# A change to a kernel

A Trainium2 kernel in Tile for eight cores. Each change is traced through the code before it is run; then its result is given, and at the end why.

## The inputs

From the reference program:

~~~python
kernel_name = 'mk_conv_seq_d1_conv_nhwc512_d904c1'
_drawn_inputs = setup_float32
def setup_float32(seed: int = 0):
    np.random.seed(seed)
    _w = jnp.asarray
    def _rec_inputs():
        import jax
        import jax.numpy as jnp
        _gk = jax.random.key(0)
        x = 7.22e-05 + 1 * jax.random.normal(jax.random.fold_in(_gk, 1), (16, 32, 32, 512), jnp.float32)
        return x
    x = _rec_inputs()
    def _L0_conv_setup():
        import jax, jax.numpy as jnp
        import numpy as np
        N_HEADS = 8
        GROUPS = 32
        EPS = 1e-06
        def _group_norm(x, scale, bias):
            B, T, C = x.shape
            xg = x.reshape(B, T, GROUPS, C // GROUPS)
            mean = xg.mean(axis=(1, 3), keepdims=True)
            var = xg.var(axis=(1, 3), keepdims=True)
            xg = (xg - mean) * jax.lax.rsqrt(var + EPS)
            return xg.reshape(B, T, C) * scale + bias
        def _qkv_attention(qkv):
            bs, length, width = qkv.shape
            ch = width // (3 * N_HEADS)
            q, k, v = jnp.split(qkv, 3, axis=-1)
            scale = 1.0 / np.sqrt(np.sqrt(ch))
            q = (q * scale).reshape(bs * N_HEADS, length, ch)
            k = (k * scale).reshape(bs * N_HEADS, length, ch)
            v = v.reshape(bs * N_HEADS, length, ch)
            weight = jnp.einsum('btc,bsc->bts', q, k)
            weight = jax.nn.softmax(weight.astype(jnp.float32), axis=-1).astype(qkv.dtype)
            a = jnp.einsum('bts,bsc->btc', weight, v)
            return a.reshape(bs, length, -1)
        key = jax.random.key(0)
        ks = jax.random.split(key, 4)
        B, H, W, C = (16, 32, 32, 512)
        x = jax.random.normal(ks[0], (B, H, W, C), dtype=jnp.float32)
        norm_scale = jnp.ones((C,), dtype=jnp.float32)
        norm_bias = jnp.zeros((C,), dtype=jnp.float32)
        qkv_w = jax.random.normal(ks[1], (C, 3 * C), dtype=jnp.float32) / np.sqrt(C)
        qkv_b = jax.random.normal(ks[2], (3 * C,), dtype=jnp.float32) * 0.02
        proj_w = jax.random.normal(ks[3], (C, C), dtype=jnp.float32) / np.sqrt(C)
        proj_b = jnp.zeros((C,), dtype=jnp.float32)
        return {'x': x, 'norm_scale': norm_scale, 'norm_bias': norm_bias, 'qkv_w': qkv_w, 'qkv_b': qkv_b, 'proj_w': proj_w, 'proj_b': proj_b}
    _L0_conv_all = _L0_conv_setup()
    _L0_conv_in = {k: v for k, v in _L0_conv_all.items() if k in ('norm_scale', 'norm_bias', 'qkv_w', 'qkv_b', 'proj_w', 'proj_b', )}
    del _L0_conv_all
    return {
        "x": x,
        "L0_conv_norm_scale": _L0_conv_in["norm_scale"],
        "L0_conv_norm_bias": _L0_conv_in["norm_bias"],
        "L0_conv_qkv_w": _L0_conv_in["qkv_w"],
        "L0_conv_qkv_b": _L0_conv_in["qkv_b"],
        "L0_conv_proj_w": _L0_conv_in["proj_w"],
        "L0_conv_proj_b": _L0_conv_in["proj_b"],
    }
def setup_float32(seed=0):
    import zlib
    import numpy as np
    out = dict(_drawn_inputs(seed))
    spreads = {'L0_conv_norm_scale': (1.0, 0.6),
     'L0_conv_norm_bias': (0.0, 0.1),
     'L0_conv_proj_b': (0.0, 0.1)}
    factors = {'L0_conv_qkv_b': 8.0}
    for name, (base, spread) in spreads.items():
        noise = np.random.default_rng([zlib.crc32(name.encode()), seed]).standard_normal(out[name].shape)
        drawn = base * np.exp(spread * noise) if base else spread * noise
        out[name] = jnp.asarray(drawn.astype(out[name].dtype))
    for name, factor in factors.items():
        out[name] = (out[name] * factor).astype(out[name].dtype)
    return out
def setup_inputs():
    return {k: jnp.asarray(v).astype(jnp.bfloat16) for k, v in setup_float32(0).items()}
~~~

## The kernel

This version passes the check below.

~~~python
import contextlib
import concourse.bass as bass
from concourse import mybir
from concourse.kernels.custom_comms.operand import get_peer_info
from concourse.libnrt import PhysicalAddress, ArmIdentity
BF = mybir.dt.bfloat16
F32 = mybir.dt.float32
ALU = mybir.AluOpType
ACTF = mybir.ActivationFunctionType
ENG = mybir.EngineType
Z_MIN, Z_MAX = 1e-20, 1e20
NH = 16
GP = 3
VW = 66
def input_shard_spec():
    return {"x": (("core_a", "core_b", "hbm"), None, None, None)}
def kernel(tc, ins, outs):
    nc = tc.nc
    x = ins["x"].rearrange("b h w c -> (b h w) c")
    out = outs[0].rearrange("b h w c -> (b h w) c")
    gam, bet = ins["L0_conv_norm_scale"], ins["L0_conv_norm_bias"]
    qkv_w, qkv_b = ins["L0_conv_qkv_w"], ins["L0_conv_qkv_b"]
    proj_w, proj_b = ins["L0_conv_proj_w"], ins["L0_conv_proj_b"]
    stage = nc.dram_tensor("stage", [8, NH - 1, 128, 512], BF)
    stage_l = nc.dram_tensor("stage_l", [8, 2, 128, 256], BF)
    with tc.sbuf_pool(name="const", bufs=1) as cp, \
         contextlib.ExitStack() as ps_stack:
        wp = ps_stack.enter_context(tc.sbuf_pool(name="work", bufs=3))
        psS = ps_stack.enter_context(tc.psum_pool(name="psS", bufs=3))
        psF = ps_stack.enter_context(tc.psum_pool(name="psF", bufs=2))
        x_sb = [cp.tile([128, 4, 512], BF, name=f"x{i}") for i in range(4)]
        xb_all = cp.tile([128, NH, 512], BF, name="xb_all")
        xb = [xb_all[:, h] for h in range(NH)]
        wq = cp.tile([128, 4, 1536], BF, name="wq")
        wpj = cp.tile([128, 4, 512], BF, name="wpj")
        prow = cp.tile([16, 128], BF, name="prow")
        prm = cp.tile([128, 16], F32, name="prm")
        mhalf = cp.tile([128, 4], F32, name="mhalf")
        ident = cp.tile([128, 128], BF, name="ident")
        ones = cp.tile([128, 2], BF, name="ones")
        junk = cp.tile([128, 2], F32, name="junk")
        warm = cp.tile([128, 512], BF, name="warm")
        gavg = [cp.tile([128, 128], F32, name=f"gavg{b}") for b in range(2)]
        vb = cp.tile([128, 512], BF, name="vb")
        pb = cp.tile([128, 512], BF, name="pb")
        xT = [cp.tile([128, 4, 1024], BF, name=f"xT{b}") for b in range(2)]
        q_all = cp.tile([128, NH, 8, 128], BF, name="q_all")
        qd = [q_all[:, h] for h in range(NH)]
        k_all = cp.tile([128, NH, 4, 128], BF, name="k_all")
        kT = [k_all[:, h] for h in range(NH)]
        v_all = cp.tile([128, NH, 8, VW], BF, name="v_all")
        v = [v_all[:, h] for h in range(NH)]
        o = [cp.tile([128, 512], BF, name=f"o{h}") for h in range(NH - 1)]
        o_l = [cp.tile([128, 256], BF, name=f"ol{c}") for c in range(2)]
        rz = cp.tile([128, 2 * NH, 4], F32, name="rz")
        mv = [cp.tile([128, 4, 2], F32, name=f"mv{b}") for b in range(2)]
        ab = [cp.tile([128, 2, 4], F32, name=f"ab{b}") for b in range(2)]
        zok = cp.tile([128, 8 * NH], F32, name="zok")
        zcnt = cp.tile([128, 1], F32, name="zcnt")
        onesf = cp.tile([128, 128], F32, name="onesf")
        mine = cp.tile([16, 16], F32, name="mine")
        every = cp.tile([16, 8, 16], F32, name="every")
        flag = cp.tile([1, 1], F32, name="flag")
        flag_i = cp.tile([1, 1], mybir.dt.int32, name="flag_i")
        st1 = cp.tile([128, 4, 4, 6], F32, name="st1")
        xr = x.rearrange("(g t p) c -> g p t c", t=2, p=128)
        def load_x(eng, i):
            eng.dma_start(out=x_sb[i // 2][:, 2 * (i % 2):2 * (i % 2) + 2, :], in_=xr[i])
        wr = qkv_w.rearrange("(k p) n -> p k n", p=128)
        load_x(nc.sync, 0)
        load_x(nc.scalar, 1)
        nc.scalar.dma_start(out=prow[0:4, :], in_=gam.rearrange("(k p) -> k p", p=128))
        nc.scalar.dma_start(out=prow[4:8, :], in_=bet.rearrange("(k p) -> k p", p=128))
        nc.scalar.dma_start(out=prow[8:16, :], in_=qkv_b[0:1024].rearrange("(k p) -> k p", p=128))
        load_x(nc.sync, 2)
        load_x(nc.sync, 3)
        nc.sync.dma_start(out=wq[:, :, 0:512], in_=wr[:, :, 0:512])
        nc.sync.dma_start(out=wq[:, :, 512:1024], in_=wr[:, :, 512:1024])
        nc.sync.dma_start(out=wq[:, :, 1024:1536], in_=wr[:, :, 1024:1536])
        nc.sync.dma_start(out=vb[:], in_=qkv_b[1024:1536].partition_broadcast(128))
        nc.sync.dma_start(out=pb[:], in_=proj_b[:].partition_broadcast(128))
        nc.sync.dma_start(out=wpj[:], in_=proj_w.rearrange("(k p) n -> p k n", p=128))
        for i in range(4, 8):
            load_x(nc.sync, i)
        CY = 1.0 / 1.95
        class Clock:
            pe, act, dve = 0.0, 0.0, 0.0
            f_free = [0.0, 0.0]
            f_next = 0
            s_free = [0.0, 0.0, 0.0]
            s_next = 0
            rows = 128
        ck = Clock()
        def pe_run(cost, rows, after):
            ck.pe = max(ck.pe, after)
            if rows != ck.rows:
                ck.pe += 109
                ck.rows = rows
            ck.pe += cost
        def f_at():
            return ck.f_free[ck.f_next]
        def f_begin(after=0.0):
            ck.pe = max(ck.pe, after, f_at())
        def pe_step(cost):
            pe_run(cost, 128, 0.0)
        def f_end(dve_cost):
            ck.dve = max(ck.dve, ck.pe + 200) + dve_cost
            ck.f_free[ck.f_next] = ck.dve + 150
            ck.f_next ^= 1
            return ck.dve + 150
        def f_tile(shape, dt):
            return psF.tile(shape, dt, name="F", tag="F")
        def transpose_part(i):
            f_begin()
            ps = f_tile([128, 4, 128], BF)
            for k in range(4):
                nc.tensor.transpose(ps[:, k, :], x_sb[2 + i // 4][:, i % 4, k * 128:(k + 1) * 128], ident[:])
            pe_step(512 * CY)
            nc.vector.tensor_copy(xT[1][:, :, i * 128:(i + 1) * 128], ps[:])
            f_end(340)
            yield 263
        def stat_part(i):
            for k in range(2 * (i % 2), 2 * (i % 2) + 2):
                nc.vector.bn_stats(st1[:, k, i // 2, :], xT[1][:, k, (i // 2) * 256:(i // 2) * 256 + 256])
            ck.dve = max(ck.dve, ck.pe) + 660
            yield 20
        def var_of(mean, e2, var):
            nc.scalar.activation(var, mean, ACTF.Square)
            nc.vector.scalar_tensor_tensor(var, e2, 1e-6, var, ALU.add, ALU.subtract)
            nc.vector.tensor_scalar(var, var, 1e-6, None, ALU.max)
        def scale_offset(b, mg, rs):
            nc.vector.tensor_tensor(ab[b][:, 0, :], rs, prm[:, 0:4], ALU.mult)
            nc.vector.tensor_tensor(mg, mg, rs, ALU.mult)
            nc.vector.tensor_tensor(ab[b][:, 1, :], prm[:, 4:8], mg, ALU.subtract)
        def stat_end():
            for k in range(4):
                nc.vector.bn_aggr(mv[1][:, k, :], st1[:, k, :, :])
            m2 = wp.tile([128, 4], F32, name="m2")
            nc.vector.tensor_tensor(m2[:], mv[1][:, :, 0], mv[1][:, :, 0], ALU.mult)
            nc.vector.tensor_tensor(mv[1][:, :, 1], mv[1][:, :, 1], m2[:], ALU.add)
            ck.dve = max(ck.dve, ck.pe) + 1200
            stat_done.append(ck.dve + 200)
            yield 20
        stat_done = []
        def chain1():
            f_begin(stat_done[0])
            gp = f_tile([128, 4, 2], F32)
            nc.tensor.matmul(gp[:], gavg[1][:], mv[1][:], start=True, stop=True)
            gs = cp.tile([128, 4, 2], F32, name="gs1")
            mg = cp.tile([128, 4], F32, name="mg1")
            var = cp.tile([128, 4], F32, name="var1")
            nc.vector.tensor_copy(gs[:], gp[:])
            nc.vector.tensor_tensor(var[:], gs[:, :, 0], gs[:, :, 0], ALU.mult)
            nc.vector.scalar_tensor_tensor(var[:], gs[:, :, 1], 1e-6, var[:], ALU.add, ALU.subtract)
            nc.vector.tensor_scalar(var[:], var[:], 1e-6, None, ALU.max)
            nc.gpsimd.tensor_tensor(var[:], var[:], mhalf[:], ALU.pow)
            nc.vector.tensor_tensor(mg[:], gs[:, :, 0], prm[:, 0:4], ALU.mult)
            late.extend([mg, var])
            pe_step(300)
            f_end(700)
            ck.dve += 1000
            yield 300
        late = []
        def chain1_end():
            scale_offset(1, late[0][:], late[1][:])
            ck.dve += 500
            yield 20
        def normalise(b, k, t0, t1):
            nc.vector.tensor_scalar(xT[b][:, k, t0:t1], xT[b][:, k, t0:t1], ab[b][:, 0, k:k + 1],
                                    ab[b][:, 1, k:k + 1], ALU.mult, ALU.add)
            ck.dve = max(ck.dve, ck.pe) + 160 + (t1 - t0) * 0.3
        def normalise1(k):
            normalise(1, k, 0, 1024)
            yield 20
        def qk_tile(which, h):
            b, t0 = h // 8, (h % 8) * 128
            f_begin()
            ps = f_tile([128, 4, 128], F32)
            for j in range(4):
                col = which * 512 + j * 128
                for k in range(4):
                    nc.tensor.matmul(ps[:, j, :], wq[:, k, col:col + 128], xT[b][:, k, t0:t0 + 128],
                                     start=(j == 0 and k == 0), stop=(j == 3 and k == 3), skip_group_check=True)
                pe_step(512 * CY)
                if j < 3:
                    yield 263
            bias = prm[:, 8 + which * 4:12 + which * 4].unsqueeze(2)
            if which == 1:
                f_end(605)
                for j0, j1 in ((0, 1), (1, 4)) if h == 0 else ((0, 4),):
                    nc.vector.tensor_tensor(kT[h][:, j0:j1, :], ps[:, j0:j1, :],
                                            bias[:, j0:j1].to_broadcast([128, j1 - j0, 128]), ALU.add)
            else:
                q5 = qd[h][:].rearrange("p (j r) t -> p j r t", r=2)
                nc.vector.tensor_tensor(q5[:, :, 0, :], ps[:], bias.to_broadcast([128, 4, 128]), ALU.add)
                f_end(605)
                for d, s in ((64, 0), (0, 64)):
                    nc.vector.tensor_copy(q5[d:d + 64, :, 1, :], q5[s:s + 64, :, 0, :])
                    ck.dve += 210
            qk_done[h] = ck.dve + 150
            yield 263
        def v_tile(h):
            b, t0 = h // 8, (h % 8) * 128
            f_begin()
            ps = f_tile([128, 512], F32)
            for k in range(4):
                nc.tensor.matmul(ps[:], xT[b][:, k, t0:t0 + 128], wq[:, k, 1024:1536], start=(k == 0), stop=(k == 3))
                pe_step(512 * CY)
                if k < 3:
                    yield 263
            nc.vector.tensor_tensor(v[h][:, :, 0:64], ps[:].rearrange("p (a c) -> p a c", c=64),
                                    vb[:].rearrange("p (a c) -> p a c", c=64), ALU.add)
            v_done[h] = f_end(605)
            yield 263
        pt, exp_done, qk_done, v_done, last = {}, {}, {}, {}, {}
        def s_pair(p):
            hh, j = p // 4, p % 4
            h, th = hh // 2, hh % 2
            ps = psS.tile([128, 2, 512], F32, name="S", tag="S")
            for r in range(2):
                nc.tensor.matmul(ps[:, r, :], kT[h][64 * r:64 * r + 64, j, :],
                                 qd[h][64 * r:64 * r + 64, 4 * th:4 * th + 4, :], start=True, stop=True)
            if j == 0:
                pt[hh] = wp.tile([128, 4, 2, 512], BF, name="pt", bufs=4)
            nc.scalar.activation(pt[hh][:, j, :, :], ps[:], ACTF.Exp, scale=0.125)
            pe_run(512 * CY, 64, ck.s_free[ck.s_next])
            ck.act = max(ck.act, ck.pe + 200) + 905
            exp_done[p] = ck.s_free[ck.s_next] = ck.act + 150
            ck.s_next = (ck.s_next + 1) % 3
        a_t, aT_t = {}, {}
        tr_ready, pj_ready = {}, {}
        def av_at(hh, j=3):
            return max(exp_done[4 * hh + j], f_at(), v_done[hh // 2])
        def av_mm(ps, hh, j):
            h = hh // 2
            for r in range(2):
                for tt in range(4):
                    c = (tt ^ r) * 128
                    nc.tensor.matmul(ps[:, tt, 0:65], pt[hh][:, j, r, c:c + 128], v[h][:, 2 * j + r, 0:65],
                                     start=(j == 0 and r == 0 and tt == 0), stop=(j == 3 and r == 1 and tt == 3),
                                     skip_group_check=True)
        def av_norm(ps, hh):
            h, th = hh // 2, hh % 2
            if th == 0:
                a_t[h] = wp.tile([128, 8, 64], BF, name="a")
            nc.vector.reciprocal(rz[:, hh, :].unsqueeze(2), ps[:, :, 64:65])
            nc.vector.tensor_tensor(a_t[h][:, 4 * th:4 * th + 4, :], ps[:, :, 0:64],
                                    rz[:, hh, :].unsqueeze(2).to_broadcast([128, 4, 64]), ALU.mult)
        def av_half(hh):
            f_begin(av_at(hh))
            ps = f_tile([128, 4, 128], F32)
            for j in range(4):
                av_mm(ps, hh, j)
                pe_step(8 * 33.4)
                if j < 3:
                    yield 0
            av_norm(ps, hh)
            done = f_end(555)
            if hh % 2:
                tr_ready[hh // 2] = done
            yield 0
        def last_tr(th, ps):
            av = a_t[NH - 1][:].rearrange("p a c -> p (a c)")
            for k in range(2):
                nc.tensor.transpose(ps[:, k, :], av[:, (2 * th + k) * 128:(2 * th + k + 1) * 128], ident[:])
            last[th] = wp.tile([128, 2, 128], BF, name=f"aTl{th}", bufs=1)
            nc.vector.tensor_copy(last[th][:], ps[:])
        def last_pj(th, c, ps):
            for k in range(2):
                nc.tensor.matmul(ps[:], last[th][:, k, :], wpj[:, 2 * th + k, c * 256:c * 256 + 256],
                                 start=(th == 0 and k == 0), stop=(th == 1 and k == 1))
        def finish_last():
            last_tr(0, f_tile([128, 2, 128], BF))
            av = f_tile([128, 4, 128], F32)
            av_mm(av, 2 * NH - 1, 0)
            av_mm(av, 2 * NH - 1, 1)
            pj = [psS.tile([128, 256], F32, name=f"pj{c}", tag="S") for c in range(2)]
            for c in range(2):
                last_pj(0, c, pj[c])
            av_mm(av, 2 * NH - 1, 2)
            av_mm(av, 2 * NH - 1, 3)
            av_norm(av, 2 * NH - 1)
            rzf = rz[:].rearrange("p a b -> p (a b)")
            nc.vector.tensor_scalar(zok[:], rzf, Z_MIN, None, ALU.is_ge)
            nc.vector.scalar_tensor_tensor(zok[:], rzf, Z_MAX, zok[:], ALU.is_le, ALU.mult, accum_out=zcnt[:])
            last_tr(1, psS.tile([128, 2, 128], BF, name="trl", tag="S"))
            for c in range(2):
                last_pj(1, c, pj[c])
                nc.vector.tensor_tensor(o_l[c][:], pj[c][:], xb[NH - 1][:, c * 256:c * 256 + 256], ALU.add)
            cnt = f_tile([128, 16], F32)
            nc.tensor.matmul(cnt[:], onesf[:], zcnt[:].to_broadcast([128, 16]), start=True, stop=True)
            nc.vector.tensor_scalar(mine[:], cnt[0:16, :], 128.0 * 8 * NH - 0.5, None, ALU.is_ge)
        def tr_tile(h):
            f_begin(tr_ready[h])
            ps = f_tile([128, 4, 128], BF)
            av = a_t.pop(h)[:].rearrange("p a c -> p (a c)")
            for k in range(4):
                nc.tensor.transpose(ps[:, k, :], av[:, k * 128:(k + 1) * 128], ident[:])
            aT_t[h] = wp.tile([128, 4, 128], BF, name="aT")
            nc.vector.tensor_copy(aT_t[h][:], ps[:])
            pe_step(512 * CY)
            pj_ready[h] = f_end(340)
            yield 263
        def pj_tile(h):
            f_begin(pj_ready[h])
            ps = f_tile([128, 512], F32)
            at = aT_t.pop(h)
            for k in range(4):
                nc.tensor.matmul(ps[:], at[:, k, :], wpj[:, k, :], start=(k == 0), stop=(k == 3))
                pe_step(512 * CY)
                if k < 3:
                    yield 263
            nc.vector.tensor_tensor(o[h][:], ps[:], xb[h][:], ALU.add)
            f_end(605)
            yield 263
        def xb_tile(h):
            nc.gpsimd.tensor_tensor(xb[h][:], x_sb[h // 4][:, h % 4, :], pb[:], ALU.add)
        with tc.manual_schedule(engines={ENG.PE, ENG.Activation, ENG.DVE, ENG.Pool}):
            nc.vector.memset(warm[:], 0.0)
            nc.vector.memset(ones[:], 1.0)
            nc.scalar.activation(junk[:, 0:1], ones[:, 0:1], ACTF.Sqrt)
            nc.gpsimd.memset(ident[:], 1.0)
            nc.gpsimd.affine_select(out=ident[:], in_=ident[:], compare_op=ALU.is_equal, fill=0.0, base=0,
                                    pattern=[[-1, 128]], channel_multiplier=1)
            for b, n in ((0, 16 * 1024.0), (1, 16.0)):
                nc.gpsimd.memset(gavg[b][:], 1.0 / n)
                g3 = gavg[b][:].rearrange("p (a c) -> p a c", c=16)
                nc.gpsimd.affine_select(out=g3, in_=g3, compare_op=ALU.is_ge, fill=0.0, base=0,
                                        pattern=[[-16, 8], [0, 16]], channel_multiplier=1)
                nc.gpsimd.affine_select(out=g3, in_=g3, compare_op=ALU.is_ge, fill=0.0, base=15,
                                        pattern=[[16, 8], [0, 16]], channel_multiplier=-1)
            nc.gpsimd.memset(mhalf[:], -0.5)
            for h in range(8):
                nc.gpsimd.memset(v[h][:, :, 64:66], 1.0)
            wps = psF.tile([128, 512], F32, name="wps", tag="F")
            for i in range(5):
                nc.tensor.matmul(wps[:], warm[:, 0:128], warm[:], start=True, stop=True)
            prow_ps = f_tile([128, 16], BF)
            gram = psS.tile([128, 2, 512], F32, name="gram", tag="S")
            def gram_part(tb):
                for k in range(4):
                    xk = x_sb[tb // 4][:, tb % 4, k * 128:(k + 1) * 128]
                    nc.tensor.matmul(gram[:, 0, k * 128:(k + 1) * 128], xk, xk, start=(tb == 0 and k == 0),
                                     stop=(tb == 7 and k == 3), skip_group_check=True)
                    nc.tensor.matmul(gram[:, 1, k:k + 1], xk, ones[:, 0:1], start=(tb == 0 and k == 0),
                                     stop=(tb == 7 and k == 3), skip_group_check=True)
            def tr_x0_mm(i, ps):
                for t in range(2):
                    for k in range(4):
                        nc.tensor.transpose(ps[:, k, t * 128:(t + 1) * 128],
                                            x_sb[i // 2][:, 2 * (i % 2) + t, k * 128:(k + 1) * 128], ident[:])
            def tr_x0_copy(i, ps):
                nc.scalar.copy(xT[0][:, :, i * 256:(i + 1) * 256], ps[:])
            def tr_x0(i, ps):
                tr_x0_mm(i, ps)
                tr_x0_copy(i, ps)
            for tb in range(8):
                gram_part(tb)
            tr_x0(0, psS.tile([128, 4, 256], BF, name="tp0", tag="S"))
            tps = [psS.tile([128, 4, 256], BF, name="tp1", tag="S")]
            nc.tensor.transpose(prow_ps[:], prow[:], ident[0:16, 0:16])
            for i in (2, 3):
                tps.append(f_tile([128, 4, 256], BF))
            for i in range(1, 4):
                tr_x0_mm(i, tps[i - 1])
            dscr = wp.tile([128, 4, 128], BF, name="dscr")
            for k in range(4):
                nc.vector.scalar_tensor_tensor(dscr[:, k, :], gram[:, 0, k * 128:(k + 1) * 128], 1.0, ident[:],
                                               ALU.mult, ALU.mult, accum_out=mv[0][:, k, 1:2])
            nc.vector.tensor_copy(mv[0][:, :, 0], gram[:, 1, 0:4])
            nc.vector.tensor_copy(prm[:], prow_ps[:])
            gp = psS.tile([128, 4, 2], F32, name="gp", tag="S")
            nc.tensor.matmul(gp[:], gavg[0][:], mv[0][:], start=True, stop=True)
            tr_x0_copy(2, tps[1])
            wps = psS.tile([128, 512], F32, name="wps2", tag="S")
            for i in range(5):
                nc.tensor.matmul(wps[:], warm[:, 0:128], warm[:], start=True, stop=True)
            mg = cp.tile([128, 4], F32, name="mg0")
            var = cp.tile([128, 4], F32, name="var0")
            var_of(gp[:, :, 0], gp[:, :, 1], var[:])
            nc.vector.tensor_tensor(mg[:], gp[:, :, 0], prm[:, 0:4], ALU.mult)
            nc.scalar.activation(var[:], var[:], ACTF.Sqrt)
            tr_x0_copy(3, tps[2])
            nc.vector.reciprocal(var[:], var[:])
            scale_offset(0, mg[:], var[:])
            for k in range(3):
                normalise(0, k, 0, 128)
            nc.scalar.activation(xT[0][:, 3, 0:128], xT[0][:, 3, 0:128], ACTF.Identity,
                                 bias=ab[0][:, 1, 3:4], scale=ab[0][:, 0, 3:4])
            tr_x0_copy(1, tps[0])
            nc.scalar.activation(junk[:, 1:2], ones[:, 0:1], ACTF.Exp)
            for w in range(2):
                for _ in qk_tile(w, 0):
                    pass
            for k in range(4):
                normalise(0, k, 128, 1024)
            for f in range(0, 3):
                xb_tile(f)
            ck.pe = ck.act = 0.0
            ck.dve = 2000.0
            ck.f_free = [0.0, 0.0]
            qk_done[0] = 0.0
            fill = []
            for i in range(8):
                fill.append((10 + 3 * i, 263, transpose_part, (i,)))
                if i % 2:
                    for z in (0, 1):
                        fill.append((11 + 3 * i + z, 20, stat_part, (i - 1 + z,)))
            fill.append((35, 20, stat_end, ()))
            fill.append((38, 300, chain1, ()))
            fill.append((40, 20, chain1_end, ()))
            for k in range(4):
                fill.append((41 + k, 20, normalise1, (k,)))
            for h in range(NH):
                if h:
                    fill.append((h * 8 - 3, 1050, qk_tile, (0, h)))
                    fill.append((h * 8 - 1, 1050, qk_tile, (1, h)))
                fill.append((h * 8 + 4, 1050, v_tile, (h,)))
                if h < NH - 1:
                    early = 3 if h == NH - 2 else 0
                    fill.append(((h + 1) * 8 + 3 - early, 263, tr_tile, (h,)))
                    fill.append(((h + 1) * 8 + 6 - early, 1050, pj_tile, (h,)))
            fill.sort(key=lambda f: f[0])
            fill_xb = list(range(3, NH))
            chain_fns = (transpose_part, stat_part, stat_end, chain1, chain1_end, normalise1)
            def ready(f):
                chain = [g for g in fill if g[2] in chain_fns]
                if chain and (f[2] in chain_fns and f is not chain[0] or f[2] in (qk_tile, v_tile) and f[3][-1] >= 8):
                    return 1e18
                if f[2] is chain1:
                    return stat_done[0] if stat_done else 1e18
                if f[2] is tr_tile:
                    return tr_ready.get(f[3][0], 1e18)
                if f[2] is pj_tile:
                    return pj_ready.get(f[3][0], 1e18)
                return 0.0
            credit, avq, hh_next, p0, job = 0.0, [], 0, 0, None
            while p0 < 128 or job or avq and avq[0] < 2 * NH - 1 or fill:
                force = [f for f in fill if f[2] is qk_tile and f[3][1] * 8 <= p0 + GP - 1]
                s_at = None
                if p0 < 128 and not force and len(avq) <= 2 and (p0 + GP - 1) // 8 in qk_done or p0 >= 126 and p0 < 128:
                    s_at = max(ck.s_free[(ck.s_next + i) % 3] - 263 * i for i in range(GP))
                    s_at = max(s_at, qk_done[min(127, p0 + GP - 1) // 8])
                if s_at is not None and s_at <= ck.pe + 20 and credit <= 0:
                    what = 'S'
                elif job:
                    what = 'J'
                else:
                    av = None
                    if avq and avq[0] < 2 * NH - 1:
                        need = [f for f in fill if f[2] is v_tile and f[3][0] == avq[0] // 2]
                        if need:
                            force = force or need
                        else:
                            av = av_at(avq[0])
                    chain = [f for f in fill if f[2] in chain_fns]
                    if force and chain and force[0][3][-1] >= 8:
                        force = chain
                    cand = None
                    for f in force[:1] or fill:
                        if f[2] in (stat_part, stat_end, chain1_end, normalise1):
                            at = max(ck.pe, ck.dve - 700, ready(f))
                        else:
                            at = max(f_at(), ready(f))
                        if at < 1e17 and (cand is None or at < cand[0] - 1):
                            cand = (at, f)
                            if at <= ck.pe:
                                break
                    opts = []
                    if av is not None:
                        opts.append((max(av, ck.pe + 20), 0, 'A'))
                    if cand:
                        opts.append((max(cand[0], ck.pe + 20), 1 if credit > 0 or force else 3, 'F'))
                    if s_at is not None:
                        opts.append((max(s_at, ck.pe + 20), 2, 'S'))
                    what = min(opts)[2]
                    if what == 'A':
                        job = av_half(avq.pop(0))
                    elif what == 'F':
                        fill.remove(cand[1])
                        job = cand[1][2](*cand[1][3])
                if what != 'S':
                    cost = next(job, None)
                    if cost is None:
                        job = None
                    else:
                        credit -= cost
                    continue
                for p in range(p0, min(128, p0 + GP)):
                    s_pair(p)
                if fill_xb:
                    xb_tile(fill_xb.pop(0))
                if p0 == 3:
                    for h in range(8, NH):
                        nc.gpsimd.memset(v[h][:, :, 64:66], 1.0)
                    nc.gpsimd.memset(onesf[:], 1.0)
                p0 += GP
                credit, cum = 0.0, 0.0
                for f in fill:
                    cum += f[1]
                    credit = max(credit, cum / max(1, (f[0] - p0) // GP + 1))
                credit = max(credit, cum / max(1, (128 - p0) / GP + 1))
                while 4 * hh_next + 3 < min(p0, 128):
                    avq.append(hh_next)
                    hh_next += 1
            finish_last()
            ps_stack.close()
        group = [list(range(8))]
        outr = out.rearrange("(r h p) c -> r h p c", r=8, p=128)
        with tc.collective(replica_groups=group, shared_outs=[stage[:], stage_l[:], every[:]], sems=NH + 2) as cc:
            for arm in tc.SwitchCoreId(engines=[ENG.Pool, ENG.SP]):
                rank, base, inc, peer = _route(arm)
                if rank == 0:
                    cc.wait_entry_barrier(synchronizes=[stage[:], stage_l[:], every[:]])
                    for h in range(NH - 1):
                        nc.sync.dma_start(out=out[h * 128:(h + 1) * 128, :], in_=o[h][:])
                        cc.wait_inc(cc.sems[h], inc, acquire=[stage[:, h]])
                        nc.sync.dma_start(out=outr[1:8, h], in_=stage[1:8, h])
                    for c in range(2):
                        cols = slice(c * 256, c * 256 + 256)
                        nc.sync.dma_start(out=outr[0, NH - 1][:, cols], in_=o_l[c][:])
                        cc.wait_inc(cc.sems[NH - 1 + c], inc, acquire=[stage_l[:, c]])
                        nc.sync.dma_start(out=outr[1:8, NH - 1][:, :, cols], in_=stage_l[1:8, c])
                else:
                    for i in range(NH + 1):
                        dst, src = (stage[rank, i], o[i]) if i < NH - 1 else (stage_l[rank, i - NH + 1], o_l[i - NH + 1])
                        cc.remote_dma(dst, src[:], remote_sem=cc.sems[i], pid=peer.peer_pid,
                                      routing_id=peer.peer_routing_id, dma_engine_mask=peer.peer_dma_mask)
            cc.remote_dma_broadcast_einops(every[:], mine[:], remote_sem=cc.sems[NH + 1], repeat="R p f -> S p R f")
            cc.wait_inc(cc.sems[NH + 1], 16, acquire=[every[:]])
        nc.vector.tensor_reduce(flag[:], every[0:1, :, :], mybir.AxisListType.XY, ALU.min)
        nc.vector.tensor_copy(flag_i[:], flag[:])
        good = nc.values_load(flag_i[0:1, 0:1], min_val=0, max_val=1)
        with tc.If(good == 0, preferred_fallthrough_block=False):
            stage_f = nc.dram_tensor("stage_f", [8, NH, 128, 512], BF)
            with tc.sbuf_pool(name="safe", bufs=2) as sp, \
                 tc.psum_pool(name="safe_s", bufs=1) as fps, \
                 tc.psum_pool(name="safe_t", bufs=1) as fpt:
                o_f = sp.tile([128, NH, 512], BF, name="of", bufs=1)
                with tc.For_i(0, NH, 1) as h:
                    one = bass.ds(h, 1)
                    qh = sp.tile([128, 1, 8, 128], BF, name="fq")
                    kh = sp.tile([128, 1, 512], BF, name="fk")
                    vh = sp.tile([128, 1, 8, VW], BF, name="fv")
                    nc.scalar.copy(qh[:], q_all[:, one])
                    nc.scalar.copy(kh[:], k_all[:, one].rearrange("p h j s -> p h (j s)"))
                    nc.scalar.copy(vh[:], v_all[:, one])
                    a = sp.tile([128, 8, 64], BF, name="fa")
                    for t in range(8):
                        sc = fps.tile([128, 2, 512], F32, name="fsc")
                        for r in range(2):
                            half = slice(64 * r, 64 * r + 64)
                            nc.tensor.matmul(sc[:, r, :], qh[half, 0, t ^ r, :], kh[half, 0, :], start=True, stop=True)
                        mx = sp.tile([128, 1], F32, name="fmx")
                        nc.vector.tensor_reduce(mx[:], sc[:], mybir.AxisListType.XY, ALU.max)
                        nc.vector.tensor_scalar(mx[:], mx[:], -0.125, None, ALU.mult)
                        pr = sp.tile([128, 2, 4, 128], BF, name="fpr")
                        z = sp.tile([128, 1], F32, name="fz")
                        nc.scalar.activation(pr[:].rearrange("p r j s -> p r (j s)"), sc[:], ACTF.Exp, bias=mx[:],
                                             scale=0.125, accum_out=z[:])
                        pps = fpt.tile([128, 8, 128], BF, name="fpps")
                        for i in range(8):
                            nc.tensor.transpose(pps[:, i, :], pr[:, i // 4, i % 4, :], ident[:])
                        pT = sp.tile([128, 8, 128], BF, name="fpT")
                        nc.vector.tensor_copy(pT[:], pps[:])
                        aps = fpt.tile([128, 64], F32, name="faps")
                        for i in range(8):
                            nc.tensor.matmul(aps[:], pT[:, i, :], vh[:, 0, 2 * (i % 4) + i // 4, 0:64], start=(i == 0),
                                             stop=(i == 7))
                        nc.vector.reciprocal(z[:], z[:])
                        nc.vector.tensor_scalar(a[:, t, :], aps[:], z[:, 0:1], None, ALU.mult)
                    tps = fpt.tile([128, 4, 128], BF, name="ftps")
                    for k in range(4):
                        nc.tensor.transpose(tps[:, k, :], a[:, 2 * k:2 * k + 2, :].rearrange("p a c -> p (a c)"), ident[:])
                    aT = sp.tile([128, 4, 128], BF, name="faT")
                    nc.vector.tensor_copy(aT[:], tps[:])
                    ops = fpt.tile([128, 512], F32, name="fops")
                    for k in range(4):
                        nc.tensor.matmul(ops[:], aT[:, k, :], wpj[:, k, :], start=(k == 0), stop=(k == 3))
                    nc.vector.tensor_tensor(o_f[:, one, :], ops[:].unsqueeze(1), xb_all[:, one, :], ALU.add)
                with tc.collective(replica_groups=group, shared_outs=[stage_f[:]], sems=1, stream="safe") as cc:
                    for arm in tc.SwitchCoreId(engines=[ENG.Pool, ENG.SP]):
                        rank, base, inc, peer = _route(arm)
                        if rank == 0:
                            cc.wait_entry_barrier(synchronizes=[stage_f[:]])
                            nc.sync.dma_start(out=outr[0].rearrange("h p c -> p h c"), in_=o_f[:])
                            cc.wait_inc(cc.sems[0], inc, acquire=[stage_f[:]])
                            nc.sync.dma_start(out=outr[1:8], in_=stage_f[1:8])
                        else:
                            cc.remote_dma(stage_f[rank].rearrange("h p c -> p h c"), o_f[:], remote_sem=cc.sems[0], pid=peer.peer_pid,
                                          routing_id=peer.peer_routing_id, dma_engine_mask=peer.peer_dma_mask)
def _route(arm):
    rank = arm.logical % 8
    base = arm.logical - rank
    inc = sum(bin(get_peer_info(_pa(base + r), arm.pa).peer_dma_mask).count("1") for r in range(1, 8)) if rank == 0 else 0
    return rank, base, inc, get_peer_info(arm.pa, _pa(base)) if rank else None
def _pa(logical):
    for k in range(128):
        a = ArmIdentity(k, n=128)
        if a.logical == logical:
            return a.pa
    raise KeyError(logical)
~~~

## The check

Each version is built for the chip and then run in the instruction-level simulator with its race detector on. The run must end, and the outputs must be finite and agree with the reference within bounds. A version can fail by a data race, a semaphore race, a deadlock, NaN or inf, wrong values, a read of memory that it has not written, or a refusal by the build. The simulator fills memory that was never written with NaN and refuses most reads of bytes that still belong to an earlier tile. Tile gives a tile its slot at its first write; tiles of one tag take their slots in the order in which the code first writes them, while other ready work may be reordered; a deadlock over slots is found when the kernel is built.

## Change 1, to the kernel above

~~~diff
--- before.py
+++ after.py
@@ -283,13 +283,13 @@
             rzf = rz[:].rearrange("p a b -> p (a b)")
             nc.vector.tensor_scalar(zok[:], rzf, Z_MIN, None, ALU.is_ge)
             nc.vector.scalar_tensor_tensor(zok[:], rzf, Z_MAX, zok[:], ALU.is_le, ALU.mult, accum_out=zcnt[:])
+            cnt = f_tile([128, 16], F32)
+            nc.tensor.matmul(cnt[:], onesf[:], zcnt[:].to_broadcast([128, 16]), start=True, stop=True)
+            nc.scalar.copy(mine[:], cnt[0:16, :])
             last_tr(1, psS.tile([128, 2, 128], BF, name="trl", tag="S"))
             for c in range(2):
                 last_pj(1, c, pj[c])
                 nc.vector.tensor_tensor(o_l[c][:], pj[c][:], xb[NH - 1][:, c * 256:c * 256 + 256], ALU.add)
-            cnt = f_tile([128, 16], F32)
-            nc.tensor.matmul(cnt[:], onesf[:], zcnt[:].to_broadcast([128, 16]), start=True, stop=True)
-            nc.vector.tensor_scalar(mine[:], cnt[0:16, :], 128.0 * 8 * NH - 0.5, None, ALU.is_ge)
         def tr_tile(h):
             f_begin(tr_ready[h])
             ps = f_tile([128, 4, 128], BF)
@@ -516,20 +516,25 @@
                         nc.sync.dma_start(out=out[h * 128:(h + 1) * 128, :], in_=o[h][:])
                         cc.wait_inc(cc.sems[h], inc, acquire=[stage[:, h]])
                         nc.sync.dma_start(out=outr[1:8, h], in_=stage[1:8, h])
-                    for c in range(2):
+                else:
+                    for h in range(NH - 1):
+                        cc.remote_dma(stage[rank, h], o[h][:], remote_sem=cc.sems[h], pid=peer.peer_pid,
+                                      routing_id=peer.peer_routing_id, dma_engine_mask=peer.peer_dma_mask)
+            cc.remote_dma_broadcast_einops(every[:], mine[:], remote_sem=cc.sems[NH + 1], repeat="R p f -> S p R f")
+            for arm in tc.SwitchCoreId(engines=[ENG.Pool, ENG.SP]):
+                rank, base, inc, peer = _route(arm)
+                for c in range(2):
+                    if rank == 0:
                         cols = slice(c * 256, c * 256 + 256)
                         nc.sync.dma_start(out=outr[0, NH - 1][:, cols], in_=o_l[c][:])
                         cc.wait_inc(cc.sems[NH - 1 + c], inc, acquire=[stage_l[:, c]])
                         nc.sync.dma_start(out=outr[1:8, NH - 1][:, :, cols], in_=stage_l[1:8, c])
-                else:
-                    for i in range(NH + 1):
-                        dst, src = (stage[rank, i], o[i]) if i < NH - 1 else (stage_l[rank, i - NH + 1], o_l[i - NH + 1])
-                        cc.remote_dma(dst, src[:], remote_sem=cc.sems[i], pid=peer.peer_pid,
+                    else:
+                        cc.remote_dma(stage_l[rank, c], o_l[c][:], remote_sem=cc.sems[NH - 1 + c], pid=peer.peer_pid,
                                       routing_id=peer.peer_routing_id, dma_engine_mask=peer.peer_dma_mask)
-            cc.remote_dma_broadcast_einops(every[:], mine[:], remote_sem=cc.sems[NH + 1], repeat="R p f -> S p R f")
             cc.wait_inc(cc.sems[NH + 1], 16, acquire=[every[:]])
         nc.vector.tensor_reduce(flag[:], every[0:1, :, :], mybir.AxisListType.XY, ALU.min)
-        nc.vector.tensor_copy(flag_i[:], flag[:])
+        nc.vector.tensor_scalar(flag_i[:], flag[:], 128.0 * 8 * NH - 0.5, None, ALU.is_ge)
         good = nc.values_load(flag_i[0:1, 0:1], min_val=0, max_val=1)
         with tc.If(good == 0, preferred_fallthrough_block=False):
             stage_f = nc.dram_tensor("stage_f", [8, NH, 128, 512], BF)
@@ -539,36 +544,40 @@
                 o_f = sp.tile([128, NH, 512], BF, name="of", bufs=1)
                 with tc.For_i(0, NH, 1) as h:
                     one = bass.ds(h, 1)
-                    qh = sp.tile([128, 1, 8, 128], BF, name="fq")
                     kh = sp.tile([128, 1, 512], BF, name="fk")
                     vh = sp.tile([128, 1, 8, VW], BF, name="fv")
-                    nc.scalar.copy(qh[:], q_all[:, one])
+                    qh = sp.tile([128, 1, 1024], BF, name="fq")
                     nc.scalar.copy(kh[:], k_all[:, one].rearrange("p h j s -> p h (j s)"))
                     nc.scalar.copy(vh[:], v_all[:, one])
+                    nc.scalar.copy(qh[:], q_all[:, one].rearrange("p h b t -> p h (b t)"))
                     a = sp.tile([128, 8, 64], BF, name="fa")
-                    for t in range(8):
-                        sc = fps.tile([128, 2, 512], F32, name="fsc")
-                        for r in range(2):
-                            half = slice(64 * r, 64 * r + 64)
-                            nc.tensor.matmul(sc[:, r, :], qh[half, 0, t ^ r, :], kh[half, 0, :], start=True, stop=True)
-                        mx = sp.tile([128, 1], F32, name="fmx")
-                        nc.vector.tensor_reduce(mx[:], sc[:], mybir.AxisListType.XY, ALU.max)
-                        nc.vector.tensor_scalar(mx[:], mx[:], -0.125, None, ALU.mult)
-                        pr = sp.tile([128, 2, 4, 128], BF, name="fpr")
-                        z = sp.tile([128, 1], F32, name="fz")
-                        nc.scalar.activation(pr[:].rearrange("p r j s -> p r (j s)"), sc[:], ACTF.Exp, bias=mx[:],
-                                             scale=0.125, accum_out=z[:])
-                        pps = fpt.tile([128, 8, 128], BF, name="fpps")
-                        for i in range(8):
-                            nc.tensor.transpose(pps[:, i, :], pr[:, i // 4, i % 4, :], ident[:])
-                        pT = sp.tile([128, 8, 128], BF, name="fpT")
-                        nc.vector.tensor_copy(pT[:], pps[:])
-                        aps = fpt.tile([128, 64], F32, name="faps")
-                        for i in range(8):
-                            nc.tensor.matmul(aps[:], pT[:, i, :], vh[:, 0, 2 * (i % 4) + i // 4, 0:64], start=(i == 0),
-                                             stop=(i == 7))
-                        nc.vector.reciprocal(z[:], z[:])
-                        nc.vector.tensor_scalar(a[:, t, :], aps[:], z[:, 0:1], None, ALU.mult)
+                    with tc.For_i(0, 4, 1) as t2:
+                        q2 = sp.tile([128, 1, 2, 128], BF, name="fq2")
+                        nc.scalar.copy(q2[:], qh[:, 0, :].rearrange("p (u b t) -> p u b t", u=4, b=2)[:, bass.ds(t2, 1)])
+                        for t in range(2):
+                            sc = fps.tile([128, 2, 512], F32, name="fsc")
+                            for r in range(2):
+                                half = slice(64 * r, 64 * r + 64)
+                                nc.tensor.matmul(sc[:, r, :], q2[half, 0, t ^ r, :], kh[half, 0, :], start=True, stop=True)
+                            mx = sp.tile([128, 1], F32, name="fmx")
+                            nc.vector.tensor_reduce(mx[:], sc[:], mybir.AxisListType.XY, ALU.max)
+                            nc.vector.tensor_scalar(mx[:], mx[:], -0.125, None, ALU.mult)
+                            pr = sp.tile([128, 2, 4, 128], BF, name="fpr")
+                            z = sp.tile([128, 1], F32, name="fz")
+                            nc.scalar.activation(pr[:].rearrange("p r j s -> p r (j s)"), sc[:], ACTF.Exp, bias=mx[:],
+                                                 scale=0.125, accum_out=z[:])
+                            pps = fpt.tile([128, 8, 128], BF, name="fpps")
+                            for i in range(8):
+                                nc.tensor.transpose(pps[:, i, :], pr[:, i // 4, i % 4, :], ident[:])
+                            pT = sp.tile([128, 8, 128], BF, name="fpT")
+                            nc.vector.tensor_copy(pT[:], pps[:])
+                            aps = fpt.tile([128, 64], F32, name="faps")
+                            for i in range(8):
+                                nc.tensor.matmul(aps[:], pT[:, i, :], vh[:, 0, 2 * (i % 4) + i // 4, 0:64], start=(i == 0),
+                                                 stop=(i == 7))
+                            nc.vector.reciprocal(z[:], z[:])
+                            nc.vector.tensor_scalar(a[:].rearrange("p (u b) c -> p u b c", b=2)[:, bass.ds(t2, 1), t, :],
+                                                    aps[:].unsqueeze(1), z[:, 0:1], None, ALU.mult)
                     tps = fpt.tile([128, 4, 128], BF, name="ftps")
                     for k in range(4):
                         nc.tensor.transpose(tps[:, k, :], a[:, 2 * k:2 * k + 2, :].rearrange("p a c -> p (a c)"), ident[:])
~~~

### Trace

1. Hunks in order.
   - `finish_last`: `cnt` (tag F, `psF`, 2 bufs), its matmul and the write of `mine` move ahead of `last_tr(1, ...)`. The write becomes `nc.scalar.copy`, so `mine` holds a raw count.
   - Collective: one `SwitchCoreId` becomes two, with the broadcast of `mine` to `every` between them. `stage` with sems 0..14 stays in the first; `stage_l` with sems 15 and 16 goes to the second; sem 17 is the broadcast's.
   - After the collective: `flag_i` comes from `tensor_scalar ... is_ge` with 16383.5.
   - Fallback: `fq` becomes [128,1,1024] and is copied last. The eight-trip Python loop becomes `tc.For_i(0, 4, 1) as t2` around two trips, with new tag `fq2`, a dynamic read of `qh` and a dynamic write of `a`.

2. Tag F slots. In `finish_last` the F tiles are first written in the order `last_tr(0)` tile, `av`, `cnt`. With two buffers, `cnt` takes the slot of the `last_tr(0)` tile. Its last reader is `nc.vector.tensor_copy(last[th][:], ps[:])`, which stands earlier on DVE. `av` keeps the other slot, and its readers in `av_norm` come before the zok lines. No cycle arises here.

3. Tag S slots. `pj0`, `pj1` and `trl` fill the three S buffers, as before, each two banks. Could `cnt`, with `start=True`, disturb the open groups of `pj[0]` and `pj[1]`? The Trainium skill's PSUM page says that `first_mm` clears bits only in the 2 KiB bank of its output, over the quadrants written. `cnt` is in an F bank, `pj` in S banks. The sums of `last_pj(0, ...)` survive until `last_pj(1, ...)`.

4. Engine order under `manual_schedule`. PE: `av_mm` 2 and 3, cnt matmul, transposes of `last_tr(1)`, `last_pj(1)`. The cnt matmul waits for `zcnt`, written by DVE after `av_norm`. DVE needs only `av` for that and nothing later from PE. ACT reaches the copy of `mine` after every Exp, and waits for cnt. DVE then goes on to the copy in `last_tr(1)`. Every wait points back, so no ring closes.

5. Operands of the moved lines. `onesf` is memset on Pool in the `p0 == 3` branch, well before. `zcnt` is written by `accum_out=zcnt[:]`. ACT reads fp32 PSUM `cnt[0:16, :]` and writes fp32 SBUF [16,16], both legal. All 256 elements of `mine` are written.

6. Does the test keep its meaning? `zok` has 8 * 16 = 128 columns, each 0 or 1, so a good `zcnt` is 128.0 and the sum over 128 partitions is 16384, exact in fp32. The minimum over eight ranks is 16384 only if all are good; 16384 >= 16383.5 gives 1. One bad entry gives 16383 and so 0. `flag_i` is int32 in SBUF, written with 0 or 1, inside `min_val=0, max_val=1`. `every[0:1]` holds 8 * 16 counts on partition 0, which the broadcast fills from all ranks before `wait_inc(cc.sems[NH + 1], 16, ...)` lets the reduce read.

7. Semaphores across the split. Sem 0: seven peers send `o[0]`, rank 0 waits `inc`. Sem 14: the same with `o[14]`. Sems 15 and 16: in the second switch c = 0 and c = 1, with `cc.sems[NH - 1 + c]` on both sides. Sem 17: broadcast only. The highest index is 17 with `sems=NH + 2` = 18. Each semaphore keeps one kind of increment and one wait, so no foreign increment can meet a wait.

8. Could the collective now hang? Rank 0 waits on sems 0..14, then broadcasts, then waits on 15 and 16. Ranks 1..7 send `o[0..14]` with no wait on rank 0's data, broadcast, then send `o_l`. The wait for sem 17 stands after the second switch on every core, and all broadcasts stand before it. Rank 0's broadcast is delayed by its fifteen waits, yet peers meet those without needing it. No cycle between cores.

9. Is `stage_l` still guarded? `cc.wait_entry_barrier(synchronizes=[stage[:], stage_l[:], every[:]])` remains rank 0's first act, and its reads follow `acquire=[stage_l[:, c]]`. Peer r writes `stage_l[r, c]`, r = 1..7; rank 0 reads `stage_l[1:8, c]`. The columns `c*256` to `c*256+255` match `o_l[c]`. `mine` is complete before the broadcast through its tracked ACT write, and `o_l` is read only in the second switch, after the DVE adds.

10. Fallback indices. `qh[:, 0, :]` as (u=4, b=2, t=128) sliced at t2 is [128,1,2,128], the shape of `q2`. Trip t2=0: blocks 0, 1. Middle t2=2: 4, 5. Last t2=3: 6, 7. The old `t ^ r` with r in {0,1} flips only the low bit, so block 2*t2 + (t ^ r) equals the old one: old t=5, r=1 gives 4; new t2=2, t=1, r=1 gives element 0 of the pair, which is 4. `a` is [128,4,2,64] at [ds, t], shape [128,1,64], and `aps[:].unsqueeze(1)` matches. Both matmul operands start at partition 64*r.

11. Who writes `a` before the transposes? Four trips times two write all eight blocks, and the reads stand after the inner loop. `a` is declared outside the loop that writes it, the same relation as `o_f` to the outer loop. `kh`, `vh` and `qh` are all written before the inner loop. `fq2` adds 2 * 512 B; const is near 152 KiB and the safe pool near 38 KiB, under the 208 KiB. PSUM: `fsc` 2 banks and `fpps`, `faps`, `ftps`, `fops` 4, six of eight after `ps_stack.close()`.

12. Weighing. No fault was found. The riskiest new access is the broadcast from between two switches, along with `stage_l` traffic in the second. It is closed by the separate semaphores 15, 16 and 17 and the final `cc.wait_inc(cc.sems[NH + 1], 16, acquire=[every[:]])`. A smaller risk is the nested dynamic loop as the builder treats it. The forecast is a pass.

Verdict before the run: it passes the check (chance of passing: 83 in 100).

### Result

The version passed the check.

## Why change 1 passed

A near version deadlocked:

~~~text
concourse.bass_interp.DeadlockException: Deadlock detected!
 Core 2 deadlocked waiting for Sem121 (DVE_88), sem=246 is_ge 248 in instruction I-14091
 Core 2 deadlocked waiting for Sem121 (DVE_88), sem=246 is_ge 248 in instruction I-14088
~~~

From that version to this one (the hunks that bear on the fault; one other is left out):

~~~diff
--- before.py
+++ after.py
@@ -508,6 +508,4 @@
         group = [list(range(8))]
         outr = out.rearrange("(r h p) c -> r h p c", r=8, p=128)
-        def tell_all(cc):
-            cc.remote_dma_broadcast_einops(every[:], mine[:], remote_sem=cc.sems[NH + 1], repeat="R p f -> S p R f")
         with tc.collective(replica_groups=group, shared_outs=[stage[:], stage_l[:], every[:]], sems=NH + 2) as cc:
             for arm in tc.SwitchCoreId(engines=[ENG.Pool, ENG.SP]):
@@ -515,22 +513,27 @@
                 if rank == 0:
                     cc.wait_entry_barrier(synchronizes=[stage[:], stage_l[:], every[:]])
-                    tell_all(cc)
                     for h in range(NH - 1):
                         nc.sync.dma_start(out=out[h * 128:(h + 1) * 128, :], in_=o[h][:])
                         cc.wait_inc(cc.sems[h], inc, acquire=[stage[:, h]])
                         nc.sync.dma_start(out=outr[1:8, h], in_=stage[1:8, h])
-                    for c in range(2):
+                else:
+                    for h in range(NH - 1):
+                        cc.remote_dma(stage[rank, h], o[h][:], remote_sem=cc.sems[h], pid=peer.peer_pid,
+                                      routing_id=peer.peer_routing_id, dma_engine_mask=peer.peer_dma_mask)
+            cc.remote_dma_broadcast_einops(every[:], mine[:], remote_sem=cc.sems[NH + 1], repeat="R p f -> S p R f")
+            for arm in tc.SwitchCoreId(engines=[ENG.Pool, ENG.SP]):
+                rank, base, inc, peer = _route(arm)
+                for c in range(2):
+                    if rank == 0:
                         cols = slice(c * 256, c * 256 + 256)
                         nc.sync.dma_start(out=outr[0, NH - 1][:, cols], in_=o_l[c][:])
                         cc.wait_inc(cc.sems[NH - 1 + c], inc, acquire=[stage_l[:, c]])
                         nc.sync.dma_start(out=outr[1:8, NH - 1][:, :, cols], in_=stage_l[1:8, c])
-                else:
-                    for i in range(NH + 1):
-                        dst, src = (stage[rank, i], o[i]) if i < NH - 1 else (stage_l[rank, i - NH + 1], o_l[i - NH + 1])
-                        cc.remote_dma(dst, src[:], remote_sem=cc.sems[i], pid=peer.peer_pid,
+                    else:
+                        cc.remote_dma(stage_l[rank, c], o_l[c][:], remote_sem=cc.sems[NH - 1 + c], pid=peer.peer_pid,
                                       routing_id=peer.peer_routing_id, dma_engine_mask=peer.peer_dma_mask)
             cc.wait_inc(cc.sems[NH + 1], 16, acquire=[every[:]])
         nc.vector.tensor_reduce(flag[:], every[0:1, :, :], mybir.AxisListType.XY, ALU.min)
-        nc.vector.tensor_copy(flag_i[:], flag[:])
+        nc.vector.tensor_scalar(flag_i[:], flag[:], 128.0 * 8 * NH - 0.5, None, ALU.is_ge)
         good = nc.values_load(flag_i[0:1, 0:1], min_val=0, max_val=1)
         with tc.If(good == 0, preferred_fallthrough_block=False):
~~~

The easiest place to break was the count on `cc.sems[NH + 1]`. By the tools' rule, this push with `repeat=` adds 2 per sender to every receiver, so `cc.wait_inc(cc.sems[NH + 1], 16, acquire=[every[:]])` needs all 8 cores to send. In this version `cc.remote_dma_broadcast_einops(every[:], mine[:], ...)` stands between the two `SwitchCoreId` loops, outside every arm, so each core runs it: 8 * 2 = 16.

In the near version the only printed call is `tell_all(cc)` under `if rank == 0:`. The `else` arm holds only `cc.remote_dma`, and no broadcast follows the join, only the `cc.wait_inc` for 16. Each receiver would gain 2 of 16.

The read of `every` in `tensor_reduce` then never starts. The message fits: `sem=246 is_ge 248` leaves two DVE instructions undone, likely the `tensor_reduce` and the `tensor_copy` into `flag_i`. I-14091 and I-14088 are likely loads of `flag_i`; the message names neither, nor the remote semaphore.

Ranks 1 to 7 raise rank 0's sems 15 and 16 only by `cc.remote_dma` in their arm, and rank 0's arm announces them with the matching `wait_inc`, so splitting the switch keeps those counts. The passing kernel was protected by the same unconditional broadcast, placed after its single switch.

On a chip. No chip run of this version is shown, and a pass in the simulator leaves that open.

The trace in hindsight. The forecast was right. Step 8 decided it: every rank broadcasts, and no core needs another core's later act. It did not count 8 senders * 2 = 16, the figure on which the near version fails.

False in step 8: "Rank 0 waits on sems 0..14, then broadcasts" and "Rank 0's broadcast is delayed by its fifteen waits". `cc.wait_inc` executes nothing by default and holds no engine; later accesses to `stage[:, h]` wait, and the broadcast touches `every` and `mine`. The finding of no cycle stands without those words.

The result settles step 12's doubt about the nested dynamic loop as far as the build goes. Whether the fallback branch ran is not shown.

To carry over. When a broadcast is moved into or out of a per-core switch, count the cores that still execute it, multiply by what each sender adds (2 for the `repeat=` push here), and compare with the count that `cc.wait_inc` announces.
